# A change to a kernel

A Trainium2 kernel in raw Bass for eight cores. Each change is traced through the code before it is run; then its result is given, and at the end why.

## The inputs

From the reference program:

~~~python
kernel_name = 'mk_recurrent_d1_jaxref_1024_e2ddec'
def setup_inputs(seed: int = 0):
    np.random.seed(seed)
    _w = jnp.asarray
    def _L0_attn_setup():
        import jax, jax.numpy as jnp
        import numpy as np
        D_MODEL = 1024
        N_HEAD = 16
        HEAD_DIM = D_MODEL // N_HEAD
        def _split_heads(x):
            B, L, D = x.shape
            return x.reshape(B, L, N_HEAD, HEAD_DIM).transpose(0, 2, 1, 3)
        key = jax.random.key(seed)
        ks = jax.random.split(key, 11)
        B, L = (1, 2048)
        s = 1.0 / np.sqrt(D_MODEL)
        return {'q': jax.random.normal(ks[0], (B, L, D_MODEL), jnp.float32), 'k': jax.random.normal(ks[1], (B, L, D_MODEL), jnp.float32), 'v': jax.random.normal(ks[2], (B, L, D_MODEL), jnp.float32), 'w_q': jax.random.normal(ks[3], (D_MODEL, D_MODEL), jnp.float32) * s, 'b_q': jax.random.normal(ks[4], (D_MODEL,), jnp.float32) * s, 'w_k': jax.random.normal(ks[5], (D_MODEL, D_MODEL), jnp.float32) * s, 'b_k': jax.random.normal(ks[6], (D_MODEL,), jnp.float32) * s, 'w_v': jax.random.normal(ks[7], (D_MODEL, D_MODEL), jnp.float32) * s, 'b_v': jax.random.normal(ks[8], (D_MODEL,), jnp.float32) * s, 'w_o': jax.random.normal(ks[9], (D_MODEL, D_MODEL), jnp.float32) * s, 'b_o': jax.random.normal(ks[10], (D_MODEL,), jnp.float32) * s}
    _L0_attn_in = _L0_attn_setup()
    def _L0_ffn_setup():
        import jax, jax.numpy as jnp
        import numpy as np
        TOP_K = 8
        CAPACITY = 512
        def _silu(x):
            return x * jax.nn.sigmoid(x)
        key = jax.random.key(seed)
        ks = jax.random.split(key, 7)
        B, S, H, E, I, Is = (2, 1024, 1024, 64, 512, 2048)
        s = 0.05
        return {'hidden_states': jax.random.normal(ks[0], (B, S, H), jnp.float32), 'gate_w': jax.random.normal(ks[1], (H, E), jnp.float32) * s, 'shared_gate_w': jax.random.normal(ks[2], (H, 1), jnp.float32) * s, 'shared_gate_up_w': jax.random.normal(ks[3], (H, 2 * Is), jnp.float32) * s, 'shared_down_w': jax.random.normal(ks[4], (Is, H), jnp.float32) * s, 'expert_gate_up_w': jax.random.normal(ks[5], (E, H, 2 * I), jnp.float32) * s, 'expert_down_w': jax.random.normal(ks[6], (E, I, H), jnp.float32) * s}
    _L0_ffn_in = _L0_ffn_setup()
    _d = {
        "L0_attn_q": _L0_attn_in["q"],
        "L0_attn_k": _L0_attn_in["k"],
        "L0_attn_v": _L0_attn_in["v"],
        "L0_attn_w_q": _L0_attn_in["w_q"],
        "L0_attn_b_q": _L0_attn_in["b_q"],
        "L0_attn_w_k": _L0_attn_in["w_k"],
        "L0_attn_b_k": _L0_attn_in["b_k"],
        "L0_attn_w_v": _L0_attn_in["w_v"],
        "L0_attn_b_v": _L0_attn_in["b_v"],
        "L0_attn_w_o": _L0_attn_in["w_o"],
        "L0_attn_b_o": _L0_attn_in["b_o"],
        "L0_ffn_gate_w": _L0_ffn_in["gate_w"],
        "L0_ffn_shared_gate_w": _L0_ffn_in["shared_gate_w"],
        "L0_ffn_shared_gate_up_w": _L0_ffn_in["shared_gate_up_w"],
        "L0_ffn_shared_down_w": _L0_ffn_in["shared_down_w"],
        "L0_ffn_expert_gate_up_w": _L0_ffn_in["expert_gate_up_w"],
        "L0_ffn_expert_down_w": _L0_ffn_in["expert_down_w"],
    }
    _x0 = _d["L0_attn_q"]
    _d["L0_attn_q"] = jax.random.normal(jax.random.fold_in(jax.random.key(seed), 1), (8, 4096, 1024), dtype=_x0.dtype)
    del _x0
    return _d
~~~

## The kernel

This version passes the check below. Parts that the changes do not touch are left out, as marked.

~~~python
import numpy as np
import ml_dtypes
import concourse.bass as bass
import concourse.mybir as mybir
from concourse.bass import IndirectOffsetOnAxis
from concourse.bass_utils import run_bass_kernel_spmd
F32 = mybir.dt.float32
BF16 = mybir.dt.bfloat16
I32 = mybir.dt.int32
ALU = mybir.AluOpType
AF = mybir.ActivationFunctionType
AXX = mybir.AxisListType.X
D = 1024
T = 32768
TC = 4096
NT = 32
GT = 256
NB = 8
KVL = 2048
NH = 16
# ... lines 21 to 27 stand in the diff
SCRATCH = 16384
EARLY = 12
XW = D // 2 + E
NPB = 6
class Steps:
# ... lines 33 to 37 left out
    def done(self, ins, sem=None):
        sem = self.own if sem is None else sem
        self.counted[sem] = self.counted.get(sem, 0) + 1
        ins.then_inc(sem, 1)
        self.last = (sem, self.counted[sem])
        return self.last
    def settle(self, step=None):
        step = self.last if step is None else step
        if step is not None:
            self.eng.wait_ge(step[0], step[1])
def build_nc():
# ... lines 49 to 68 left out
    d_cm = nc.dram_tensor("cmask", [128, 8], F32, kind="ExternalInput").ap()
    d_am = nc.dram_tensor("amat", [128, 1024], F32, kind="ExternalInput").ap()
    d_out = nc.dram_tensor("out", [TC, D], F32, kind="ExternalOutput").ap()
    d_xn = nc.dram_tensor("xn_scr", [TC + 128, XW], F32, kind="Internal").ap()
    d_xnfm = nc.dram_tensor("xnfm_scr", [D, TC], BF16, kind="Internal").ap()
# ... lines 74 to 80 stand in the diff
    c_id_b = nc.inline_tensor(np.eye(128).astype(ml_dtypes.bfloat16), name="c_id_b")
    c_one_b = nc.inline_tensor(np.ones((128, 128)).astype(ml_dtypes.bfloat16), name="c_one_b")
    c_mean = nc.inline_tensor(np.full((128, 128), 1.0 / D, np.float32), name="c_mean")
    c_tok = nc.inline_tensor((PAY - np.arange(TC)).astype(np.float32).reshape(NT, 128).T.copy(),
                             name="c_tok")
    c_dum = nc.inline_tensor(np.stack([TC + np.arange(128), PAY - TC - np.arange(128)],
                                      axis=1).astype(np.float32), name="c_dum")
    class Alloc:
        def __init__(self, base):
            self.cur = base
        def al(self, name, shape, dtype, align=64):
            itm = {F32: 4, BF16: 2, I32: 4}[dtype]
            per_part = int(np.prod(shape[1:])) * itm
            off = (self.cur + align - 1) // align * align
            self.cur = off + per_part
            return nc.alloc_sbuf_tensor_at(name, list(shape), dtype, offset=off)
    BASE = (nc.sbuf_base + 63) // 64 * 64
    TOP = nc.sbuf_top
    P = Alloc(BASE)
    s_id_f = P.al("s_id_f", [128, 128], F32)
    s_id_b = P.al("s_id_b", [128, 128], BF16)
    s_one_b = P.al("s_one_b", [128, 128], BF16)
# ... lines 103 to 111 left out
    s_dum = P.al("s_dum", [128, 2], F32)
    s_cst = P.al("s_cst", [128, 8], F32)
    s_tokid = P.al("s_tokid", [128, E], I32)
# ... lines 115 to 124 left out
    L_vm = a.al("L_vm", [64, TC], F32)
    s_vm = a.al("s_vm", [64, EARLY // 2 * 128], F32)
    L_a16 = a.al("L_a16", [64, 128], F32)
    L_vld = a.al("L_vld", [128, E], F32)
    L_val = a.al("L_val", [128, E], F32)
    L_tok = a.al("L_tok", [128, E], F32)
# ... lines 131 to 158 left out
    R_v2 = [a.al(f"R_v2{i}", [128, E], F32) for i in range(2)]
# ... lines 160 to 173 stand in the diff
    A_brep = a.al("A_brep", [128, D], F32)
# ... lines 175 to 190 stand in the diff
    a = Alloc(G_base)
# ... lines 192 to 234 left out
    pbC = nc.alloc_psum_tensor("pbC", [128, 512], F32)
    pbD = nc.alloc_psum_tensor("pbD", [128, 512], F32)
    pbE = nc.alloc_psum_tensor("pbE", [128, 512], F32)
    pbF = nc.alloc_psum_tensor("pbF", [128, 512], F32)
    pb = [pbA[:, 0:512], pbA[:, 512:1024], pbB[:, 0:512], pbB[:, 512:1024],
          pbC[:], pbD[:]]
# ... lines 241 to 246 left out
    def sem(name):
        if name not in named:
            named[name] = spare.pop() if spare else nc.alloc_semaphore(name)
        return named[name]
# ... lines 251 to 268 left out
    with nc.Block() as block:
        @block.sync
        def _(sp):
# ... lines 272 to 274 left out
            sp.dma_start(out=s_id_f[:], in_=c_id_f.ap()).then_inc(cst_ld, 16)
            sp.dma_start(out=s_id_b[:], in_=c_id_b.ap()).then_inc(cst_ld, 16)
            sp.dma_start(out=s_one_b[:], in_=c_one_b.ap()).then_inc(cst_ld, 16)
            sp.dma_start(out=s_tok[:], in_=c_tok.ap()).then_inc(cst_ld, 16)
            sp.dma_start(out=s_dum[:], in_=c_dum.ap()).then_inc(cst_ld, 16)
# ... lines 280 to 328 left out
    def stage_route(tag, b_lo, b_hi, tiles, vm):
# ... lines 330 to 358 left out
        with nc.Block() as block:
# ... lines 360 to 455 left out
            def _(act):
                for s in range(last + 1):
# ... lines 458 to 463 left out
                    if s < tiles:
# ... lines 465 to 470 left out
                        act.activation(out=s_rstd[:, s:s + 1], in_=R_lnt[s % 2][:], func=AF.Exp,
                                       scale=-0.5).then_inc(rstd, 1)
# ... lines 473 to 499 left out
            def _(vector):
                dv = Steps(vector, dv_own)
                for s in range(last + 1):
# ... lines 503 to 546 left out
                    if route and o % 2 == 1:
# ... lines 548 to 558 left out
                        dv.done(vector.tensor_reduce(out=R_uo[q][:],
                                                     in_=R_sel8[:].rearrange("p (r e) -> p e r", r=8),
                                                     axis=AXX, op=ALU.add))
# ... lines 562 to 572 left out
                    if s >= 3 and s % 2 == 1 and (s - 3) // 2 < ng:
# ... lines 574 to 598 left out
                        dv.done(vector.reciprocal(out=R_inv[q][:], in_=R_sum[q][:]))
                        dv.settle()
                        if g >= 2:
                            vector.wait_ge(w_st[q], 16 * (g // 2))
                        dv.done(vector.scalar_tensor_tensor(
# ... lines 604 to 610 stand in the diff
        rem_dv = sem(tag + "_rem_dv")
        rem_pe = sem(tag + "_rem_pe")
        vm_st = sem(tag + "_vm_st")
        with nc.Block() as block:
            if first:
                @block.sync
                def _(sp):
                    sp.wait_ge(rem_dv, 1)
                    sp.dma_start(out=d_vm, in_=vm).then_inc(vm_st, 16)
                    sp.wait_ge(vm_st, 16)
# ... lines 621 to 627 stand in the diff
                              L_one[:], start=True, stop=True).then_inc(rem_pe, 1)
# ... lines 629 to 638 stand in the diff
                if first:
                    dv.settle()
                    dv.done(vector.memset(L_one[:], 1.0))
                    dv.done(vector.tensor_reduce(out=L_rem[:], in_=vm, axis=AXX, op=ALU.max))
                    dv.settle()
# ... lines 644 to 657 stand in the diff
                    dv.settle()
                    dv.done(vector.tensor_scalar(out=L_min[:], in0=L_min[:], scalar1=CAP - 0.5,
                                                 scalar2=None, op0=ALU.is_lt))
                    dv.settle()
# ... lines 662 to 667 left out
    def stage_experts(tag):
# ... lines 669 to 681 left out
        with nc.Block() as block:
            @block.gpsimd
            def _(pool):
                pool.wait_ge(y_zeroed, 16 * (TC // 128 + 1))
                for e in range(E + 3):
                    if e < E:
# ... lines 688 to 691 left out
                        pool.indirect_dma_start(
                            out=C_eb[p][:], out_offset=None, in_=d_xn[:, :],
                            in_offset=IndirectOffsetOnAxis(ap=s_tokid[:, e:e + 1], axis=0)).then_inc(gather[p], 16)
# ... lines 695 to 704 left out
                    if e >= 3:
# ... lines 706 to 709 left out
                        pool.indirect_dma_start(
                            out=d_yacc[:, :],
                            out_offset=IndirectOffsetOnAxis(ap=s_tokid[:, o:o + 1], axis=0),
                            in_=C_ebo[o % 2][:], in_offset=None, compute_op=ALU.add).then_inc(sc[o % 2], 16)
# ... lines 714 to 767 left out
            def _(act):
                for e in range(E):
# ... lines 770 to 772 left out
                    act.copy(out=C_ebt[e % 2][:], in_=pbh[0][0:128, 0:1024]).then_inc(tp_cp, 1)
# ... lines 774 to 778 left out
            def _(vector):
                for e in range(E + 2):
                    if e >= 2:
# ... lines 782 to 789 left out
                        vector.tensor_scalar(out=C_ebo[o % 2][:, 512:1024], in0=pb[3][0:128, 0:512],
                                             scalar1=w, scalar2=None, op0=ALU.mult).then_inc(out_dv, 1)
# ... lines 792 to 797 left out
                    if e < E:
                        vector.wait_ge(si, e + 1)
                        if e >= 2:
                            vector.wait_ge(at_pe, e - 1)
# ... lines 802 to 808 stand in the diff
    x_gu_ld = [sem(f"x_gu_ld{i}") for i in range(2)]
# ... lines 810 to 817 stand in the diff
                       .rearrange("(p a) n -> p a n", p=128)).then_inc(x_gu_ld[e % 2], 16)
# ... lines 819 to 822 left out
    NP = NH // 2
# ... lines 824 to 833 stand in the diff
    v_act = sem("kvq_v_act")
    q_dv = sem("kvq_q_dv")
    q_st = [sem(f"kvq_q_st{i}") for i in range(4)]
    ones_pool = sem("kvq_ones")
    with nc.Block() as block:
        @block.gpsimd
        def _(pool):
            def weights(dst, src, done):
                pool.dma_start(out=dst[:].rearrange("p (c n) -> p c n", c=8),
                               in_=src.rearrange("(p c) n -> p c n", p=128)).then_inc(done, 16)
            weights(A_w[0], d_wk, w_ld[0])
# ... lines 845 to 871 stand in the diff
                        m = b * 8 + oc
                        sp.wait_ge(q_dv, m + 1)
                        sp.dma_start(out=d_qs[m * 128:(m + 1) * 128, :],
                                     in_=A_qo[m % 4][:]).then_inc(q_st[m % 4], 16)
            for m in range(56, 64):
                sp.wait_ge(q_dv, m + 1)
                sp.dma_start(out=d_qs[m * 128:(m + 1) * 128, :],
                             in_=A_qo[m % 4][:]).then_inc(q_st[m % 4], 16)
            for i in range(4):
                sp.wait_ge(q_st[i], 16 * 16)
# ... lines 882 to 892 stand in the diff
                    if m >= 4:
# ... lines 894 to 903 left out
                    bank = pb[m % 4]
                    for i in range(8):
# ... lines 906 to 908 left out
                        else:
                            mm = pe.matmul(bank[0:128, 0:512],
                                           src[:, i * 512 + (g // 2) * 128:i * 512 + (g // 2 + 1) * 128],
                                           A_w[1][:, i * D + (g % 2) * 512:i * D + (g % 2 + 1) * 512],
                                           start=(i == 0), stop=(i == 7))
                    mm.then_inc(kvq_pe, 1)
        @block.scalar
# ... lines 916 to 922 stand in the diff
        def _(vector):
            for m in range(128):
                if m < 32 or m >= 64 or m % 2:
                    vector.wait_ge(kvq_pe, m + 1)
                if m < 32:
                    sl, oc = m // 8, m % 8
                    vector.tensor_scalar(out=A_kh[oc][:, sl * 512:(sl + 1) * 512], in0=pb[m % 4][0:128, 0:512],
                                         scalar1=s_bk[:, oc:oc + 1], scalar2=None, op0=ALU.add).then_inc(k_dv, 1)
# ... lines 931 to 937 stand in the diff
                    if q >= 4:
                        vector.wait_ge(q_st[q % 4], 16 * (q // 4))
                    vector.tensor_scalar(out=A_qo[q % 4][:], in0=pb[m % 4][0:128, 0:512],
                                         scalar1=s_bq[:, q % 8:q % 8 + 1], scalar2=None, op0=ALU.add).then_inc(q_dv, 1)
            vector.wait_ge(k_dv, 32)
            vector.wait_ge(v_dv, 16)
    NS = NB * NP
# ... lines 945 to 960 left out
# ... lines 961 to 970 stand in the diff
    s_st = [sem("at_s_st0"), sem("at_s_st1")]
    x_tp = sem("x_tp")
    x_ebt = sem("x_ebt")
    x_gate = sem("x_gate")
    x_up = sem("x_up")
    x_th = sem("x_th")
    x_t1 = sem("x_t1")
    x_act = sem("x_act")
    x_at = sem("x_at")
    x_actT = sem("x_actT")
    x_dn = sem("x_dn")
    x_out = sem("x_out")
    x_add = [sem("x_add0"), sem("x_add1")]
    x_own = sem("x_own")
    fil = [pbE[:], pbF[:]]
    OP0 = 9
    LAST = NS + OP0
# ... lines 988 to 993 stand in the diff
# ... lines 994 to 998 left out
                pool.wait_ge(x_out, 2 * (e + 1))
                if e + 3 < E:
                    expert_rows(pool, e + 3)
                if e:
# ... lines 1003 to 1010 stand in the diff
            for i in range(2):
                pool.wait_ge(x_gu_ld[i], 16 * (E // 2))
                pool.wait_ge(x_dw_ld[i], 16 * (E // 2))
                pool.wait_ge(x_add[i], 16 * (E // 2))
        @block.sync
        def _(sp):
            sp.dma_start(out=A_brep[:], in_=d_bo.broadcast_to([128, D])).then_inc(bo_ld, 16)
            for n in range(2):
                sp.dma_start(out=A_q[n][:], in_=d_qs[n * 128:(n + 1) * 128, :]).then_inc(at_q_ld[n], 16)
            for n in range(LAST + 1):
# ... lines 1021 to 1025 left out
                if n > OP0:
# ... lines 1027 to 1029 left out
                    sp.dma_start(out=d_s[j * 128:(j + 1) * 128, ns * 512:(ns + 1) * 512],
# ... lines 1031 to 1054 stand in the diff
                act.wait_ge(sc_pe, g + 1)
                if g >= NPB:
                    act.wait_ge(av_pe, av_index[((g - NPB) // 16, (g - NPB) % 16)] + 1)
                act.activation(out=A_P[g % NPB][:], in_=(pbA if g % 2 == 0 else pbB)[:, 0:1024], func=AF.Exp,
                               scale=0.125).then_inc(ex_act, 1)
                if g % 16 == 3:
                    e = g // 16
# ... lines 1062 to 1068 stand in the diff
                n, k = g // 16, g % 16
# ... lines 1070 to 1074 left out
                hp = n % NP
                pe.matmul(st[:, 0:512], A_kh[hp][0:64, k * 128:(k + 1) * 128], A_q[n % 3][0:64, :],
                          start=True, stop=True)
                pe.matmul(st[:, 512:1024], A_kh[hp][64:128, k * 128:(k + 1) * 128], A_q[n % 3][64:128, :],
# ... lines 1079 to 1093 stand in the diff
                m = e - 1 - OP0
                if e:
                    pe.wait_ge(x_t1, e)
                if m >= 0:
                    pe.wait_ge(op_dv, m + 1)
# ... lines 1099 to 1107 stand in the diff
                    pe.wait_ge(x_ebt, e + 1)
                    pe.wait_ge(x_gu_ld[e % 2], 16 * (e // 2 + 1))
# ... lines 1110 to 1116 stand in the diff
            def up(e, i0, i1):
# ... lines 1118 to 1124 stand in the diff
            def act_transposed(e):
# ... lines 1126 to 1132 stand in the diff
                    if ns == 0:
                        pe.wait_ge(x_actT, e + 1)
                        pe.wait_ge(x_dw_ld[e % 2], 16 * (e // 2 + 1))
                    elif e + 1 < E:
                        pe.wait_ge(x_ebt, e + 2)
# ... lines 1138 to 1144 stand in the diff
                    mm.then_inc(x_dn, 1)
            def project(n, i0, i1):
                m = n - OP0
# ... lines 1148 to 1154 stand in the diff
                        pe.wait_ge(x_out, 2 * E)
# ... lines 1156 to 1163 left out
            def bias_row(n):
                ns = n - 2
                pe.wait_ge(x_t1, n + 1)
# ... lines 1167 to 1198 left out
        def _(vector):
            dv = Steps(vector, x_own)
# ... lines 1201 to 1223 stand in the diff
                vector.wait_ge(op_pe, m + 1)
                if j:
                    vector.wait_ge(s_st[ns], 16 * j)
                dv.done(vector.tensor_tensor(out=A_s[ns][:], in0=fil[n % 2],
                                             in1=A_brep[:, ns * 512:(ns + 1) * 512], op=ALU.add), op_dv)
            def weigh(e, ns):
                vector.wait_ge(x_dn, 2 * e + ns + 1)
# ... lines 1231 to 1243 stand in the diff
            for n in range(LAST):
                if 1 <= n <= NS:
                    release(n - 1)
                if n < E:
# ... lines 1248 to 1263 stand in the diff
                    ns = n - 2
                    vector.wait_ge(brep_pe, ns + 1)
                    vector.wait_ge(bo_ld, 16)
                    dv.done(vector.tensor_tensor(out=A_brep[:, ns * 512:(ns + 1) * 512], in0=fil[n % 2],
                                                 in1=A_brep[:, ns * 512:(ns + 1) * 512], op=ALU.add), brep_dv)
                if n < E:
# ... lines 1270 to 1280 stand in the diff
            dv.settle()
# ... lines 1282 to 1285 left out
    with nc.Block() as block:
        @block.sync
        def _(sp):
            sp.dma_start(out=A_chk[:], in_=d_den).then_inc(chk_ld, 16)
# ... lines 1290 to 1307 left out
    with nc.If(bad > 0):
        borrow_from(["kvq", "x"])
        with nc.Fori(0, NB) as blk:
# ... lines 1311 to 1325 left out
            with nc.Block() as block:
# ... lines 1327 to 1337 left out
                def _(pe):
                    pe.wait_ge(gd_q, 16)
                    for tt in range(4):
                        for h in range(NH):
# ... lines 1342 to 1351 left out
                            for c in range(2):
                                if 2 * n + c >= 2:
                                    pe.wait_ge(gd_tc, 2 * n + c - 1)
                                for k in range(8):
                                    mm = pe.transpose(pbh[c][0:128, k * 128:(k + 1) * 128],
                                                      G_P[:, (c * 8 + k) * 128:(c * 8 + k + 1) * 128], s_id_b[:])
                                mm.then_inc(gd_tp, 1)
                            pe.wait_ge(gd_tc, 2 * (n + 1))
                            if n:
# ... lines 1361 to 1367 stand in the diff
                        pe.wait_ge(gd_tc, 2 * NH * (tt + 1))
                        for i in range(8):
                            mm = pe.transpose(pbh[0][0:128, i * 128:(i + 1) * 128],
                                              G_o[:, i * 128:(i + 1) * 128], s_id_b[:])
# ... lines 1372 to 1393 left out
                def _(vector):
                    dv = Steps(vector, gd_own)
                    for tt in range(4):
                        for h in range(NH):
# ... lines 1398 to 1400 left out
                            for c in range(4):
                                dv.done(vector.tensor_reduce(out=G_m4[:, c:c + 1], in_=pb[c][0:128, 0:512],
                                                             axis=AXX, op=ALU.max))
# ... lines 1404 to 1444 left out
    with nc.If(left > 0):
# ... lines 1446 to 1448 left out
        with nc.Block() as block:
            @block.sync
            def _(sp):
                sp.dma_start(out=L_vm[:, 0:EARLY // 2 * 128], in_=d_vm).then_inc(left_dv, 16)
# ... lines 1453 to 1460 stand in the diff
    wg_ld = sem("wg_ld")
# ... lines 1462 to 1473 left out
    with nc.Block() as block:
        @block.gpsimd
        def _(pool):
# ... lines 1477 to 1480 left out
            for j in range(NT):
# ... lines 1482 to 1485 left out
                pool.tensor_tensor(out=B_out[p][:], in0=B_ffn[p][:], in1=B_x[p][:],
                                   op=ALU.add).then_inc(s_out, 1)
        @block.sync
        def _(sp):
# ... lines 1490 to 1494 left out
            for j in range(NT):
                p = j % 2
                rows = slice(j * 128, (j + 1) * 128)
                if j >= 2:
                    sp.wait_ge(s_out, j - 1)
                sp.dma_start(out=B_x[p][:], in_=d_x_own[rows, :]).then_inc(row_ld[p], 16)
                sp.dma_start(out=B_s[p][:], in_=d_s[rows, :]).then_inc(row_ld[p], 16)
                sp.dma_start(out=B_y[p][:], in_=d_yacc[rows, :]).then_inc(row_ld[p], 16)
# ... lines 1503 to 1634 left out
~~~

## The check

Each version is built for the chip and then run in the instruction-level simulator with its race detector on. The run must end, and the outputs must be finite and agree with the reference within bounds. A version can fail by a data race, a semaphore race, a deadlock, NaN or inf, wrong values, a read of memory that it has not written, or a refusal by the build. The simulator fills memory that was never written with NaN and refuses most reads of bytes that still belong to an earlier tile.

## Change 1, to the kernel above

~~~diff
--- before.py
+++ after.py
@@ -21,7 +21,7 @@
 E = 64
 K8 = 8
 CAP = 512
-LCAP = 128
+LCAP = 96
 NCORE = 8
 EPS = 1e-5
 PAY = 65536.0
@@ -74,7 +74,6 @@
     d_yacc = nc.dram_tensor("yacc_scr", [TC + 128, D], F32, kind="Internal").ap()
     d_s = nc.dram_tensor("s_scr", [TC, D], F32, kind="Internal").ap()
     d_den = nc.dram_tensor("den_scr", [2 * NB * 8, 512], F32, kind="Internal").ap()
-    d_rec = nc.dram_tensor("rec_scr", [2 * NB * 8, 512], F32, kind="Internal").ap()
     d_vm = nc.dram_tensor("vm_scr", [64, EARLY // 2 * 128], F32, kind="Internal").ap()
     d_qs = nc.dram_tensor("q_scr", [NB * 1024, 512], BF16, kind="Internal").ap()
     c_id_f = nc.inline_tensor(np.eye(128, dtype=np.float32), name="c_id_f")
@@ -160,14 +159,16 @@
     R_top = a.cur
     a = Alloc(ARENA0)
     A_kh = [a.al(f"A_kh{i}", [128, KVL], BF16) for i in range(8)]
-    A_vh = a.al("A_vh", [128, 16 * NH * 65], BF16)
+    A_vh = a.al("A_vh", [128, (16 * NH + 2) * 64], BF16)
     A_wgu = [a.al(f"A_wgu{p}", [128, 8 * D], BF16) for p in range(2)]
     A_wd = [a.al(f"A_wd{p}", [128, 4 * D], BF16) for p in range(2)]
-    A_eb = [a.al(f"A_eb{p}", [128, XW], F32) for p in range(3)]
+    A_eb = [a.al(f"A_eb{p}", [128, XW], F32) for p in range(2)]
+    b = Alloc(a.cur)
+    A_qo = [b.al(f"A_qo{i}", [128, 512], BF16) for i in range(4)]
+    A_eb.append(a.al("A_eb2", [128, XW], F32))
     A_base = a.cur
     A_w = [a.al(f"A_w{i}", [128, 8 * D], BF16) for i in range(2)]
-    A_src = [a.al(f"A_src{i}", [128, 8 * 512], BF16) for i in range(5)]
-    A_qo = [a.al(f"A_qo{i}", [128, 512], BF16) for i in range(4)]
+    A_src = [a.al(f"A_src{i}", [128, 8 * 512], BF16) for i in range(4)]
     A12_top = a.cur
     a = Alloc(A_base)
     A_wo = a.al("A_wo", [128, 8 * D], BF16)
@@ -175,16 +176,16 @@
     G_base = a.cur
     A_q = [a.al(f"A_q{i}", [128, 512], BF16) for i in range(3)]
     A_P = [a.al(f"A_P{i}", [128, 1024], BF16) for i in range(NPB)]
-    A_un = [a.al(f"A_un{i}", [65, 512], F32) for i in range(2)]
-    A_den = a.al("A_den", [128, 8], F32)
-    A_rec = a.al("A_rec", [64, 1024], F32)
+    A_un = a.al("A_un", [128, 512], F32)
+    A_den = a.al("A_den", [128, 512], F32)
+    A_rec = a.al("A_rec", [128, 512], F32)
     A_ot = [a.al(f"A_ot{i}", [128, 8 * 512], BF16) for i in range(2)]
     A_s = [a.al(f"A_s{i}", [128, 512], F32) for i in range(2)]
-    A_ebt = a.al("A_ebt", [128, D], BF16)
+    A_ebt = a.al("A_ebt", [128, 8 * LCAP], BF16)
     A_th = a.al("A_th", [128, 512], F32)
     A_t1 = a.al("A_t1", [128, 512], F32)
     A_act = a.al("A_act", [128, 512], BF16)
-    A_actT = a.al("A_actT", [128, 512], BF16)
+    A_actT = a.al("A_actT", [128, 4 * LCAP], BF16)
     A_ebo = [a.al(f"A_ebo{p}", [128, D], F32) for p in range(2)]
     A_bvr = a.al("A_bvr", [128, 8 * 128], BF16)
     A3_top = a.cur
@@ -604,7 +605,7 @@
                             out=R_W[q][:], in0=R_exm[q][:], scalar=R_inv[q][:], in1=R_sel[q][:],
                             op0=ALU.mult, op1=ALU.mult), w_dv)
                 dv.settle()
-    def stage_lists(tag, vm, first):
+    def stage_lists(tag, vm, n, first):
         round_dv = sem(tag + "_round_dv")
         lists = sem(tag + "_lists")
         ids_pe = sem(tag + "_ids_pe")
@@ -621,7 +622,7 @@
             @block.tensor
             def _(pe):
                 pe.wait_ge(lists, 1)
-                pe.transpose(pb[4][0:128, 0:64], L_a16[:], s_id_f[0:64, 0:64]).then_inc(ids_pe, 1)
+                pe.transpose(pb[4][0:n, 0:64], L_a16[:, 0:n], s_id_f[0:64, 0:64]).then_inc(ids_pe, 1)
                 if first:
                     pe.wait_ge(rem_dv, 1)
                     pe.matmul(pb[5][0:1, 0:1], L_rem[:],
@@ -629,10 +630,10 @@
             @block.vector
             def _(vector):
                 dv = Steps(vector, round_dv)
-                for rd in range(LCAP // K8):
+                for rd in range(n // K8):
                     dv.settle()
                     dv.done(vector.max(out=L_a16[:, rd * 8:(rd + 1) * 8], in_=vm),
-                            lists if rd == LCAP // K8 - 1 else None)
+                            lists if rd == n // K8 - 1 else None)
                     dv.settle()
                     dv.done(vector.match_replace(out=vm, in_to_replace=L_a16[:, rd * 8:(rd + 1) * 8],
                                                  in_values=vm, imm_value=0.0))
@@ -644,14 +645,14 @@
                     dv.done(vector.tensor_scalar(out=L_rem[:], in0=L_rem[:], scalar1=0.5, scalar2=None,
                                                  op0=ALU.is_gt), rem_dv)
                 vector.wait_ge(ids_pe, 1)
-                dv.done(vector.tensor_scalar(out=L_vld[:], in0=pb[4][0:128, 0:64], scalar1=0.5,
+                dv.done(vector.tensor_scalar(out=L_vld[0:n, :], in0=pb[4][0:n, 0:64], scalar1=0.5,
                                              scalar2=None, op0=ALU.is_gt))
-                dv.done(vector.tensor_scalar(out=L_val[:], in0=pb[4][0:128, 0:64], scalar1=-1.0,
-                                             scalar2=s_dum[:, 1:2], op0=ALU.mult, op1=ALU.add))
+                dv.done(vector.tensor_scalar(out=L_val[0:n, :], in0=pb[4][0:n, 0:64], scalar1=-1.0,
+                                             scalar2=s_dum[0:n, 1:2], op0=ALU.mult, op1=ALU.add))
                 dv.settle()
-                dv.done(vector.tensor_tensor(out=L_tok[:], in0=L_val[:], in1=L_vld[:], op=ALU.mult))
+                dv.done(vector.tensor_tensor(out=L_tok[0:n, :], in0=L_val[0:n, :], in1=L_vld[0:n, :], op=ALU.mult))
                 dv.settle()
-                dv.done(vector.tensor_scalar(out=s_tokid[:], in0=L_tok[:], scalar1=s_dum[:, 0:1],
+                dv.done(vector.tensor_scalar(out=s_tokid[0:n, :], in0=L_tok[0:n, :], scalar1=s_dum[0:n, 0:1],
                                              scalar2=None, op0=ALU.add))
                 if first:
                     dv.done(vector.tensor_reduce(out=L_min[:], in_=s_T[0:1, :], axis=AXX, op=ALU.min))
@@ -802,7 +803,7 @@
                         vector.tensor_tensor(out=C_act[e % 2][:], in0=C_sh[e % 2][:],
                                              in1=pb[1][0:128, 0:512], op=ALU.mult).then_inc(act_dv, 1)
     stage_route("route", 0, EARLY, NT, s_vm)
-    stage_lists("list", s_vm[:], True)
+    stage_lists("list", s_vm[:], LCAP, True)
     egu_rows = d_egu.rearrange("e d n -> (e d) n")
     edw_rows = d_edw.rearrange("e d n -> (e d) n")
     x_rows = [sem(f"x_rows{i}") for i in range(3)]
@@ -810,8 +811,8 @@
     x_dw_ld = [sem(f"x_dw_ld{i}") for i in range(2)]
     def expert_rows(pool, e):
         pool.indirect_dma_start(
-            out=A_eb[e % 3][:], out_offset=None, in_=d_xn[:, :],
-            in_offset=IndirectOffsetOnAxis(ap=s_tokid[:, e:e + 1], axis=0)).then_inc(x_rows[e % 3], 16)
+            out=A_eb[e % 3][0:LCAP, :], out_offset=None, in_=d_xn[:, :],
+            in_offset=IndirectOffsetOnAxis(ap=s_tokid[0:LCAP, e:e + 1], axis=0)).then_inc(x_rows[e % 3], 16)
     def expert_gate_up(pool, e):
         pool.dma_start(out=A_wgu[e % 2][:].rearrange("p (a n) -> p a n", a=8),
                        in_=egu_rows[e * D:(e + 1) * D, :]
@@ -824,10 +825,12 @@
     kfm3 = d_kfm.rearrange("(p c) t -> p c t", p=128)
     vfm3 = d_vfm.rearrange("(p c) t -> p c t", p=128)
     xnfm3 = d_xnfm.rearrange("(c p) t -> p c t", p=128)
-    vh4 = A_vh[:].rearrange("p (k h c) -> p k h c", k=16, c=65)
+    vcol = A_vh[:].rearrange("p (b d) -> p b d", d=64)
+    NO = 16 * NH + 2
+    vh4 = vcol[:, 1:1 + 16 * NH, :].rearrange("p (k h) d -> p k h d", k=16)
     w_ld = [sem("kvq_wk_ld"), sem("kvq_wv_ld"), sem("kvq_wq_ld")]
-    src_ld = [sem(f"kvq_src_ld{i}") for i in range(5)]
-    x_src_ld = [sem(f"kvq_x_src_ld{i}") for i in range(5)]
+    src_ld = [sem(f"kvq_src_ld{i}") for i in range(4)]
+    x_src_ld = [sem(f"kvq_x_src_ld{i}") for i in range(4)]
     kvq_pe = sem("kvq_pe")
     k_dv = sem("kvq_k_dv")
     v_dv = sem("kvq_v_dv")
@@ -845,27 +848,27 @@
             for n in range(8):
                 if n == 1:
                     weights(A_w[1], d_wv, w_ld[1])
-                if n >= 5:
-                    pool.wait_ge(kvq_pe, 8 * (n - 4))
+                if n >= 4:
+                    pool.wait_ge(kvq_pe, 8 * (n - 3))
                 src = kfm3[:, :, n * 512:(n + 1) * 512] if n < 4 else vfm3[:, :, (n - 4) * 512:(n - 3) * 512]
-                pool.dma_start(out=A_src[n % 5][:].rearrange("p (c t) -> p c t", c=8),
-                               in_=src).then_inc(src_ld[n % 5], 16)
+                pool.dma_start(out=A_src[n % 4][:].rearrange("p (c t) -> p c t", c=8),
+                               in_=src).then_inc(src_ld[n % 4], 16)
             pool.wait_ge(kvq_pe, 32)
             weights(A_w[0], d_wq, w_ld[2])
             pool.wait_ge(y_zeroed, 16 * (TC // 128 + 1))
-            for e in range(3):
+            for e in range(2):
                 expert_rows(pool, e)
-            for e in range(2):
                 expert_gate_up(pool, e)
                 expert_down(pool, e)
-            pool.memset(vh4[:, :, :, 64:65], 1.0).then_inc(ones_pool, 1)
-            pool.wait_ge(ones_pool, 1)
+            pool.memset(vcol[:, 0:1, :], 1.0).then_inc(ones_pool, 1)
+            pool.memset(vcol[:, 16 * NH + 1:16 * NH + 2, :], 1.0).then_inc(ones_pool, 1)
+            pool.wait_ge(ones_pool, 2)
         @block.sync
         def _(sp):
             for n in range(8, 16):
-                sp.wait_ge(kvq_pe, 8 * (n - 4))
-                sp.dma_start(out=A_src[n % 5][:].rearrange("p (c t) -> p c t", c=8),
-                             in_=xnfm3[:, :, (n - 8) * 512:(n - 7) * 512]).then_inc(x_src_ld[n % 5], 16)
+                sp.wait_ge(kvq_pe, 8 * (n - 3))
+                sp.dma_start(out=A_src[n % 4][:].rearrange("p (c t) -> p c t", c=8),
+                             in_=xnfm3[:, :, (n - 8) * 512:(n - 7) * 512]).then_inc(x_src_ld[n % 4], 16)
                 if n >= 9:
                     b = n - 9
                     for oc in range(8):
@@ -882,11 +885,11 @@
         @block.tensor
         def _(pe):
             for n in range(16):
-                src = A_src[n % 5]
+                src = A_src[n % 4]
                 if n < 8:
-                    pe.wait_ge(src_ld[n % 5], 16 * (n // 5 + 1))
+                    pe.wait_ge(src_ld[n % 4], 16 * (n // 4 + 1))
                 else:
-                    pe.wait_ge(x_src_ld[n % 5], 16 * ((n - 8) // 5 + 1))
+                    pe.wait_ge(x_src_ld[n % 4], 16 * ((n - 8) // 4 + 1))
                 pe.wait_ge(w_ld[0 if n < 4 else 1 if n < 8 else 2], 16)
                 for g in range(8):
                     m = n * 8 + g
@@ -916,7 +919,7 @@
         def _(act):
             for m in range(32, 64, 2):
                 act.wait_ge(kvq_pe, m + 1)
-                act.copy(out=vh4[:, (m - 32) // 2, 0:8, 0:64],
+                act.copy(out=vh4[:, (m - 32) // 2, 0:8, :],
                          in_=pb[m % 4][0:128, 0:512].rearrange("p (h d) -> p h d", h=8)).then_inc(v_act, 1)
             act.wait_ge(v_act, 16)
         @block.vector
@@ -931,7 +934,7 @@
                 elif m < 64:
                     if m % 2 == 0:
                         continue
-                    vector.tensor_copy(out=vh4[:, (m - 32) // 2, 8:16, 0:64],
+                    vector.tensor_copy(out=vh4[:, (m - 32) // 2, 8:16, :],
                                        in_=pb[m % 4][0:128, 0:512].rearrange("p (h d) -> p h d", h=8)).then_inc(v_dv, 1)
                 else:
                     q = m - 64
@@ -961,10 +964,7 @@
     av_pe = sem("at_av_pe")
     un_dv = sem("at_un_dv")
     den_st = sem("at_den_st")
-    den_ld = sem("at_den_ld")
     rec_dv = sem("at_rec_dv")
-    rec_st = sem("at_rec_st")
-    rec_ld = sem("at_rec_ld")
     ot_dv = sem("at_ot_dv")
     op_pe = sem("at_op_pe")
     op_dv = sem("at_op_dv")
@@ -988,6 +988,7 @@
     with nc.Block() as block:
         @block.gpsimd
         def _(pool):
+            expert_rows(pool, 2)
             pool.dma_start(out=A_wo[:].rearrange("p (c n) -> p c n", c=8),
                            in_=d_wo.rearrange("(c p) n -> p c n", p=128)).then_inc(wo_ld, 16)
             for e in range(E):
@@ -1003,8 +1004,8 @@
                     pool.wait_ge(x_add[(e - 1) % 2], 16 * ((e - 1) // 2 + 1))
                 pool.indirect_dma_start(
                     out=d_yacc[:, :],
-                    out_offset=IndirectOffsetOnAxis(ap=s_tokid[:, e:e + 1], axis=0),
-                    in_=A_ebo[e % 2][:], in_offset=None, compute_op=ALU.add).then_inc(x_add[e % 2], 16)
+                    out_offset=IndirectOffsetOnAxis(ap=s_tokid[0:LCAP, e:e + 1], axis=0),
+                    in_=A_ebo[e % 2][0:LCAP, :], in_offset=None, compute_op=ALU.add).then_inc(x_add[e % 2], 16)
             pool.wait_ge(wo_ld, 16)
             for i in range(3):
                 pool.wait_ge(x_rows[i], 16 * len(range(i, E, 3)))
@@ -1031,24 +1032,14 @@
                                  in_=A_s[ns][:]).then_inc(s_st[ns], 16)
                 if 1 <= n <= NS:
                     o = n - 1
-                    sp.wait_ge(un_dv, 2 * (o + 1))
+                    sp.wait_ge(un_dv, 4 * (o + 1))
                     for i in range(2):
                         sp.dma_start(out=d_den[2 * o + i:2 * o + i + 1, :],
-                                     in_=A_un[i][64:65, :]).then_inc(den_st, 16)
-                    sp.wait_ge(den_st, 32 * (o + 1))
-                    sp.dma_start(out=A_den[:], in_=d_den[2 * o:2 * o + 2, :]
-                                 .rearrange("r (a c) -> (r a) c", c=8)).then_inc(den_ld, 16)
-                    sp.wait_ge(rec_dv, o + 1)
-                    sp.dma_start(out=d_rec[2 * o:2 * o + 2, :].rearrange("r (a c) -> (r a) c", c=8),
-                                 in_=A_den[:]).then_inc(rec_st, 16)
-                    sp.wait_ge(rec_st, 16 * (o + 1))
-                    if o:
-                        sp.wait_ge(ot_dv, 2 * o)
-                    sp.dma_start(out=A_rec[:], in_=d_rec[2 * o:2 * o + 2, :]
-                                 .rearrange("(o r) q -> o (r q)", o=1).broadcast_to([64, 1024])).then_inc(rec_ld, 16)
+                                     in_=A_den[64 * i:64 * i + 1, :]).then_inc(den_st, 16)
             m = LAST - OP0
             for i in range(2):
                 sp.wait_ge(s_st[i], 16 * NT)
+            sp.wait_ge(den_st, 32 * NS)
         @block.scalar
         def _(act):
             for g in range(16 * NS):
@@ -1062,7 +1053,7 @@
                     act.wait_ge(x_gate, e + 1)
                     if e:
                         act.wait_ge(x_t1, e)
-                    act.activation(out=A_th[:], in_=fil[e % 2], func=AF.Tanh, scale=0.5).then_inc(x_th, 1)
+                    act.activation(out=A_th[0:LCAP, :], in_=fil[e % 2][0:LCAP, :], func=AF.Tanh, scale=0.5).then_inc(x_th, 1)
         @block.tensor
         def _(pe):
             def scores(g):
@@ -1079,15 +1070,15 @@
                           start=True, stop=True).then_inc(sc_pe, 1)
             def values(n, k):
                 g = 16 * n + k
-                hp = n % NP
+                b0 = 1 + k * NH + 2 * (n % NP)
                 pe.wait_ge(ex_act, g + 1)
                 if k == 0 and n:
-                    pe.wait_ge(un_dv, 2 * n - 1)
-                pe.matmul(pbC[0:65, :], vh4[:, k, 2 * hp, :], A_P[g % NPB][:, 0:512],
+                    pe.wait_ge(un_dv, 4 * n - 2)
+                pe.matmul(pbC[:], vcol[:, b0:NO:NO - 1 - b0, :], A_P[g % NPB][:, 0:512],
                           start=(k == 0), stop=(k == 15))
                 if k == 0 and n:
-                    pe.wait_ge(un_dv, 2 * n)
-                pe.matmul(pbD[0:65, :], vh4[:, k, 2 * hp + 1, :], A_P[g % NPB][:, 512:1024],
+                    pe.wait_ge(un_dv, 4 * n)
+                pe.matmul(pbD[:], vcol[:, 0:b0 + 2:b0 + 1, :], A_P[g % NPB][:, 512:1024],
                           start=(k == 0), stop=(k == 15)).then_inc(av_pe, 1)
             def rows_transposed(e):
                 pe.wait_ge(x_rows[e % 3], 16 * (e // 3 + 1))
@@ -1099,9 +1090,9 @@
                 if 2 <= e - 1 <= 3:
                     pe.wait_ge(brep_dv, e - 2)
                 bank = fil[(e - 1) % 2].bitcast(BF16)
-                rows = A_eb[e % 3][:, 0:D // 2].bitcast(BF16)
+                rows = A_eb[e % 3][0:LCAP, 0:D // 2].bitcast(BF16)
                 for i in range(8):
-                    mm = pe.transpose(bank[:, i * 128:(i + 1) * 128], rows[:, i:D:8], s_id_b[:])
+                    mm = pe.transpose(bank[:, i * LCAP:(i + 1) * LCAP], rows[:, i:D:8], s_id_b[0:LCAP, 0:LCAP])
                 mm.then_inc(x_tp, 1)
             def gate(e, i0, i1):
                 if i0 == 0:
@@ -1110,7 +1101,7 @@
                     if e:
                         pe.wait_ge(x_out, 2 * e - 1)
                 for i in range(i0, i1):
-                    mm = pe.matmul(fil[e % 2], A_ebt[:, i * 128:(i + 1) * 128],
+                    mm = pe.matmul(fil[e % 2][0:LCAP, :], A_ebt[:, i * LCAP:(i + 1) * LCAP],
                                    A_wgu[e % 2][:, i * D:i * D + 512], start=(i == 0), stop=(i == 7))
                 if i1 == 8:
                     mm.then_inc(x_gate, 1)
@@ -1118,7 +1109,7 @@
                 if i0 == 0 and e:
                     pe.wait_ge(x_out, 2 * e)
                 for i in range(i0, i1):
-                    mm = pe.matmul(fil[1 - e % 2], A_ebt[:, i * 128:(i + 1) * 128],
+                    mm = pe.matmul(fil[1 - e % 2][0:LCAP, :], A_ebt[:, i * LCAP:(i + 1) * LCAP],
                                    A_wgu[e % 2][:, i * D + 512:(i + 1) * D], start=(i == 0), stop=(i == 7))
                 if i1 == 8:
                     mm.then_inc(x_up, 1)
@@ -1126,7 +1117,8 @@
                 pe.wait_ge(x_act, e + 1)
                 bank = fil[1 - e % 2].bitcast(BF16)
                 for i in range(4):
-                    mm = pe.transpose(bank[:, i * 128:(i + 1) * 128], A_act[:, i:512:4], s_id_b[:])
+                    mm = pe.transpose(bank[:, i * LCAP:(i + 1) * LCAP], A_act[0:LCAP, i:512:4],
+                                      s_id_b[0:LCAP, 0:LCAP])
                 mm.then_inc(x_at, 1)
             def down(e, ns, i0, i1):
                 if i0 == 0:
@@ -1138,7 +1130,7 @@
                     else:
                         pe.wait_ge(op_dv, e - OP0 + 1)
                 for i in range(i0, i1):
-                    mm = pe.matmul(fil[(1 - e % 2) if ns == 0 else e % 2], A_actT[:, i * 128:(i + 1) * 128],
+                    mm = pe.matmul(fil[(1 - e % 2) if ns == 0 else e % 2][0:LCAP, :], A_actT[:, i * LCAP:(i + 1) * LCAP],
                                    A_wd[e % 2][:, i * D + ns * 512:i * D + (ns + 1) * 512],
                                    start=(i == 0), stop=(i == 3))
                 if i1 == 4:
@@ -1148,7 +1140,7 @@
                 b, tt, ns = m // 8, (m // 2) % 4, m % 2
                 if i0 == 0:
                     if m % 8 == 0:
-                        pe.wait_ge(ot_dv, 2 * NP * (b + 1))
+                        pe.wait_ge(ot_dv, NP * (b + 1))
                     if n < E:
                         pe.wait_ge(x_t1, n + 1)
                     elif n == E:
@@ -1201,23 +1193,22 @@
             def release(n):
                 vector.wait_ge(av_pe, av_index[(n, 15)] + 1)
                 if n:
-                    vector.wait_ge(ot_dv, 2 * n)
+                    vector.wait_ge(ot_dv, n)
                     vector.wait_ge(den_st, 32 * n)
-                dv.done(vector.tensor_copy(out=A_un[0][:], in_=pbC[0:65, :]), un_dv)
-                dv.done(vector.tensor_copy(out=A_un[1][:], in_=pbD[0:65, :]), un_dv)
+                dv.done(vector.tensor_copy(out=A_den[0:64, :], in_=pbC[64:128, :]), un_dv)
+                dv.done(vector.tensor_copy(out=A_un[0:64, :], in_=pbC[0:64, :]), un_dv)
+                dv.done(vector.tensor_copy(out=A_den[64:128, :], in_=pbD[0:64, :]), un_dv)
+                dv.done(vector.tensor_copy(out=A_un[64:128, :], in_=pbD[64:128, :]), un_dv)
             def inverse(n):
-                vector.wait_ge(den_ld, 16 * (n + 1))
-                dv.done(vector.reciprocal(out=A_den[:], in_=A_den[:]), rec_dv)
+                vector.wait_ge(un_dv, 4 * (n + 1))
+                dv.done(vector.reciprocal(out=A_rec[:], in_=A_den[:]), rec_dv)
             def normalise(n):
                 b, hp = n // NP, n % NP
-                vector.wait_ge(rec_ld, 16 * (n + 1))
+                vector.wait_ge(rec_dv, n + 1)
                 if hp == 0 and b >= 2:
                     vector.wait_ge(op_pe, 8 * (b - 1))
-                ot = A_ot[b % 2][:, hp * 512:(hp + 1) * 512]
-                dv.done(vector.tensor_tensor(out=ot[0:64, :], in0=A_un[0][0:64, :], in1=A_rec[:, 0:512],
-                                             op=ALU.mult), ot_dv)
-                dv.done(vector.tensor_tensor(out=ot[64:128, :], in0=A_un[1][0:64, :], in1=A_rec[:, 512:1024],
-                                             op=ALU.mult), ot_dv)
+                dv.done(vector.tensor_tensor(out=A_ot[b % 2][:, hp * 512:(hp + 1) * 512], in0=A_un[:],
+                                             in1=A_rec[:], op=ALU.mult), ot_dv)
             def shift(n):
                 m = n - OP0
                 j, ns = m // 2, m % 2
@@ -1231,13 +1222,14 @@
                 if ns == 0 and e >= 2:
                     vector.wait_ge(x_add[e % 2], 16 * (e // 2))
                 dv.done(vector.tensor_scalar(
-                    out=A_ebo[e % 2][:, ns * 512:(ns + 1) * 512], in0=fil[(1 - e % 2) if ns == 0 else e % 2],
-                    scalar1=A_eb[e % 3][:, D // 2 + e:D // 2 + e + 1], scalar2=None, op0=ALU.mult), x_out)
+                    out=A_ebo[e % 2][0:LCAP, ns * 512:(ns + 1) * 512],
+                    in0=fil[(1 - e % 2) if ns == 0 else e % 2][0:LCAP, :],
+                    scalar1=A_eb[e % 3][0:LCAP, D // 2 + e:D // 2 + e + 1], scalar2=None, op0=ALU.mult), x_out)
             def rows_out(e):
                 vector.wait_ge(x_tp, e + 1)
                 if e:
                     vector.wait_ge(x_up, e)
-                dv.done(vector.tensor_copy(out=A_ebt[:], in_=fil[(e - 1) % 2].bitcast(BF16)), x_ebt)
+                dv.done(vector.tensor_copy(out=A_ebt[:], in_=fil[(e - 1) % 2].bitcast(BF16)[:, 0:8 * LCAP]), x_ebt)
             dv.done(vector.tensor_copy(out=A_bvr[:].rearrange("p (c m) -> p c m", c=8),
                                        in_=s_bvt[:].unsqueeze(2).to_broadcast([128, 8, 128])), bv_dv)
             rows_out(0)
@@ -1248,16 +1240,21 @@
                     vector.wait_ge(x_th, n + 1)
                     if n:
                         dv.settle()
-                    dv.done(vector.scalar_tensor_tensor(out=A_t1[:], in0=A_th[:], scalar=1.0, in1=fil[n % 2],
+                    dv.done(vector.scalar_tensor_tensor(out=A_t1[0:LCAP, :], in0=A_th[0:LCAP, :], scalar=1.0,
+                                                        in1=fil[n % 2][0:LCAP, :],
                                                         op0=ALU.add, op1=ALU.mult), x_t1)
+                if 1 <= n <= NS:
+                    inverse(n - 1)
+                if n < E:
                     vector.wait_ge(x_up, n + 1)
                     if n:
                         vector.wait_ge(x_at, n)
-                    dv.settle()
-                    dv.done(vector.scalar_tensor_tensor(out=A_act[:], in0=A_t1[:], scalar=0.5,
-                                                        in1=fil[1 - n % 2], op0=ALU.mult, op1=ALU.mult), x_act)
+                    vector.wait_ge(x_t1, n + 1)
+                    dv.done(vector.scalar_tensor_tensor(out=A_act[0:LCAP, :], in0=A_t1[0:LCAP, :], scalar=0.5,
+                                                        in1=fil[1 - n % 2][0:LCAP, :], op0=ALU.mult,
+                                                        op1=ALU.mult), x_act)
                 if 1 <= n <= NS:
-                    inverse(n - 1)
+                    normalise(n - 1)
                 if n >= OP0:
                     shift(n)
                 if 2 <= n <= 3:
@@ -1270,11 +1267,9 @@
                     vector.wait_ge(x_at, n + 1)
                     if n:
                         vector.wait_ge(x_dn, 2 * n)
-                    dv.done(vector.tensor_copy(out=A_actT[:], in_=fil[1 - n % 2].bitcast(BF16)[:, 0:512]), x_actT)
+                    dv.done(vector.tensor_copy(out=A_actT[:], in_=fil[1 - n % 2].bitcast(BF16)[:, 0:4 * LCAP]), x_actT)
                     if n + 1 < E:
                         rows_out(n + 1)
-                if 1 <= n <= NS:
-                    normalise(n - 1)
                 if n < E:
                     weigh(n, 0)
                     weigh(n, 1)
@@ -1361,7 +1356,7 @@
                                 pe.wait_ge(gd_o, n)
                             for k in range(16):
                                 mm = pe.matmul(pb[4][0:128, 0:64], G_PT[:, k * 128:(k + 1) * 128],
-                                               vh4[:, k, h, 0:64],
+                                               vh4[:, k, h, :],
                                                start=(k == 0), stop=(k == 15))
                             mm.then_inc(gd_av, 1)
                         pe.wait_ge(gd_o, (tt + 1) * NH)
@@ -1453,8 +1448,8 @@
                 sp.wait_ge(left_dv, 16)
         stage_route("route", EARLY, GT // 4, 0, L_vm)
         clear_stage(["list"])
-        with nc.Fori(0, CAP // LCAP - 1):
-            stage_lists("list", L_vm[:], False)
+        with nc.Fori(0, (CAP - LCAP + 127) // 128):
+            stage_lists("list", L_vm[:], 128, False)
             stage_experts("expert")
             clear_stage(["list", "expert"])
     spare.clear()
~~~

### Trace

1. Hunks in order.
- `LCAP` goes from 128 to 96, and `d_rec` is dropped.
- `A_vh` becomes 258 blocks of 64. `A_qo` moves onto a side allocator `b` that starts where `A_eb2` starts. `A_src` goes from 5 slots to 4.
- `A_un`, `A_den` and `A_rec` become [128,512]. `A_ebt` and `A_actT` shrink.
- `stage_lists` takes a row count `n`, touching `L_a16`, `L_vld`, `L_val`, `L_tok`, `s_tokid`, `pb[4]`.
- `expert_rows` gathers 96 rows.
- `vcol`, `NO` and `vh4` are redefined, with ones in blocks 0 and 257.
- Source waits change to `8 * (n - 3)`, and the semaphores use `n % 4`. The gather for expert 2 moves to the attention block.
- The sync queue loses the reciprocal round trip. `un_dv` counts four per step and `ot_dv` one.
- Expert matmuls, transposes and vector ops run on 96 rows. `inverse` and `normalise` move earlier.
- The leftover loop count is `(CAP - LCAP + 127) // 128`, with n = 128.

2. Do the 96-row lists cover CAP? The first list runs 96/8 = 12 rounds. The leftover loop runs (512-96+127)//128 = 543//128 = 4 trips of 128 rows. 96 + 512 = 608, which is at least 512. Every access to `s_tokid` in the first pass takes `0:LCAP`, and the list writes rows 0:96 before it. In the leftover pass n = 128 writes all rows before `stage_experts` reads them. Nothing unwritten is read.

3. Is the new layout disjoint? XW = 512 + 64 = 576 fp32, so each `A_eb` takes 2304 bytes, an exact multiple of 64. Let X be `a.cur` after `A_eb1`, already 64-aligned.
- `b = Alloc(a.cur)` puts `A_qo[0]` at X..X+1024, `A_qo[1]` at X+1024..2048, `A_qo[2]` at X+2048..3072, `A_qo[3]` at X+3072..4096.
- `a` does not advance with `b`. `A_eb2` takes X..X+2304, so `A_base` = X+2304 and `A_w[0]` starts there.
- The four `A_qo` tiles therefore reach 4096 - 2304 = 1792 bytes into `A_w[0]`. `A_qo[2]` covers bf16 elements 0..383 of `A_w[0]` (its first 128 elements lie before it), and `A_qo[3]` covers elements 384..895.
- The `A_eb2` part of the overlap is separated by the block end: the gather for e = 2 is now the first pool instruction of the attention block, and sync waits `q_st[i]` for 16 * 16 before its block ends.

4. Is `A_w[0]` live while `A_qo` is written? Pool runs `weights(A_w[0], d_wq, w_ld[2])` after `kvq_pe` reaches 32, and the PE waits `w_ld[2]` for n = 8..15. The printed V branch reads `A_w[1]`; the branch for K and Q is left out at 906 to 908. Q comes out as one 128-feature chunk per m (`s_bq[:, q % 8:q % 8 + 1]` is a per-partition bias and the destination is `d_qs[m * 128...]`), so its stationary operand is a 128-column slice of the wq weights. The only place wq is loaded is `A_w[0]`. Chunk i, group oc would be elements i*1024 + oc*128 onward, and for i = 0 groups 0 to 6 cover elements 0..895.

5. Are those writes and reads ordered? Take q = 3 (m = 67). The vector engine waits `kvq_pe` at 68 and then writes `A_qo[3]`, elements 384..895 of `A_w[0]`. The PE after m = 67 goes on to m = 68, group 4, which reads elements 512..639 at i = 0. Its bank is `pb[0]`, last used by m = 64, so its bank wait (left out, under `if m >= 4`) needs only the evacuation of m = 64, `q_dv` at 1. With four banks rotating, nothing printed makes it need `q_dv` at 4. The write of q = 3 and the read of m = 68 have no order between them.
- Middle trip: q = 6 (m = 70) writes `A_qo[2]`, elements 0..383. PE m = 72, group 0, reads elements 0..127 and needs only m = 68 evacuated. Unordered again.
- Independently of timing, from n = 9 on chunk 0 of wq holds Q outputs, so q is also wrong. wq is loaded once and never restored.

6. Source ring of four. n = 4 waits `kvq_pe` at 8, which is n = 0 finished. n = 8 waits 40, which is n = 4 finished. n = 15 waits 96, which is n = 11 finished. PE waits 16*(n//4+1) at n = 7 give 32 on slot 3, loaded twice. For n = 15, (15-8)//4+1 = 2, also matching. The ring closes.

7. Strided value operands. `vcol[:, b0:NO:NO - 1 - b0, :]` at b0 = 1 gives blocks 1 and 257. At b0 = 255 the step is 2 and gives 255 and 257. `0:b0 + 2:b0 + 1` gives 0 and b0+1. Each is 2*64 = 128 columns. `pbC` holds head 2hp in partitions 0 to 63 and its sum in 64 to 127; `pbD` is the reverse. The copies in `release` put each sum beside its head.

8. Attention semaphores. `values` for C waits 4n-2, after the two copies out of `pbC`, and for D waits 4n. `release(n)` waits `ot_dv` n and `den_st` 32n, covering reuse of `A_un`, `A_den` and, through the normalise, `A_rec`. Projection waits NP(b+1) with one `ot_dv` per step. The removed `den_ld`, `rec_st` and `rec_ld` have no remaining printed waits.

9. Expert shapes: the transposes fill 8*96 = 768 bf16 = 1536 bytes of a 2048-byte bank. `A_ebt` and the copy both take 768, `A_actT` and its copy 384. The PE identity slice is 96 by 96, matching 96 input partitions. These close.

10. Weighing: the side allocator lets `A_qo[2]` and `A_qo[3]` lie over live wq weights. The vector writes and PE weight reads are unordered, first around q = 3 against m = 68, before any wrong result leaves the projection. The same overlap would also give wrong q values, but the race detector should meet the unordered pair earlier. The forecast is a data race in SBUF, wrong values being the second possibility.

Verdict before the run: it fails with a data race (chance of passing: 4 in 100).

### Result

The version was refused by the build.

~~~text
AssertionError: matmul: the stationary operand (lhsT) lowers to [[16512, 128], [16384, 2], [1, 64]], which must be a [K, M] pattern with exactly one free dimension (got 3 dims including the partition dim); slice or rearrange lhsT so its free dims merge (the compiler back end: "RHS AP can only have one free dimension")
  line 1611, in kernel: _NC_CACHE = build_nc()
  line 1057, in build_nc: @block.tensor
  line 1174, in _: values(nk[0], nk[1])
  line 1077, in values: pe.matmul(pbC[:], vcol[:, b0:NO:NO - 1 - b0, :], A_P[g % NPB][:, 0:512],
~~~

## Trying a fix

The message prints the stationary operand of the `pbC` matmul in `values` as [[16512, 128], [16384, 2], [1, 64]]: 128 partitions of a row of 258 * 64 = 16512 elements, then two blocks 16384 apart, then 64 columns. Blocks 1 and 257 are (257 - 1) * 64 = 16384 apart, so at `b0` = 1 the two free dims cannot merge. The change's `vcol[:, b0:NO:NO - 1 - b0, :]` set this off, and `vcol[:, 0:b0 + 2:b0 + 1, :]` for `pbD` has the same slip. A repair must supply one contiguous block per matmul: values and ones go separately to partitions 0:64 and 64:128, which keeps the shared ones blocks and the readers of both banks. Trace steps 3 to 5 also hold: `A_qo[2]` and `A_qo[3]` lie over `A_w[0]`, so those two need room after `A_src`.

~~~diff
--- before.py
+++ after.py
@@ -165,9 +165,10 @@
     A_eb = [a.al(f"A_eb{p}", [128, XW], F32) for p in range(2)]
     b = Alloc(a.cur)
-    A_qo = [b.al(f"A_qo{i}", [128, 512], BF16) for i in range(4)]
+    A_qo = [b.al(f"A_qo{i}", [128, 512], BF16) for i in range(2)]
     A_eb.append(a.al("A_eb2", [128, XW], F32))
     A_base = a.cur
     A_w = [a.al(f"A_w{i}", [128, 8 * D], BF16) for i in range(2)]
     A_src = [a.al(f"A_src{i}", [128, 8 * 512], BF16) for i in range(4)]
+    A_qo += [a.al(f"A_qo{i}", [128, 512], BF16) for i in range(2, 4)]
     A12_top = a.cur
     a = Alloc(A_base)
@@ -1075,9 +1076,13 @@
                 if k == 0 and n:
                     pe.wait_ge(un_dv, 4 * n - 2)
-                pe.matmul(pbC[:], vcol[:, b0:NO:NO - 1 - b0, :], A_P[g % NPB][:, 0:512],
+                pe.matmul(pbC[0:64, :], vcol[:, b0, :], A_P[g % NPB][:, 0:512],
+                          start=(k == 0), stop=(k == 15))
+                pe.matmul(pbC[64:128, :], vcol[:, NO - 1, :], A_P[g % NPB][:, 0:512],
                           start=(k == 0), stop=(k == 15))
                 if k == 0 and n:
                     pe.wait_ge(un_dv, 4 * n)
-                pe.matmul(pbD[:], vcol[:, 0:b0 + 2:b0 + 1, :], A_P[g % NPB][:, 512:1024],
+                pe.matmul(pbD[0:64, :], vcol[:, 0, :], A_P[g % NPB][:, 512:1024],
+                          start=(k == 0), stop=(k == 15))
+                pe.matmul(pbD[64:128, :], vcol[:, b0 + 1, :], A_P[g % NPB][:, 512:1024],
                           start=(k == 0), stop=(k == 15)).then_inc(av_pe, 1)
             def rows_transposed(e):
~~~

Each stationary operand now has one free dim of 64. The two groups in a bank occupy different quadrants, so their start flags clear separate bits, and `av_pe` still follows the last matmul. `A_qo[0]` and `A_qo[1]` fill 2048 of the 2304 bytes of `A_eb2`; the other two raise `A12_top` to `A_base` + 67584, below `A3_top` at `A_base` + 80128. Remaining risks are the output start at partition 64 and a hidden fault in the reordered attention stage. A pass is likelier than not. Chance of passing: 77 in 100.

The patched version passed the check.

The pass confirms that 64-column operands build and that outputs from partition 64 give right values. It does not prove the `A_qo` hunks alone, nor was it run on a chip. The patch cures the refusal for the check. It gives up two-block operands, so `values` issues four matmuls instead of two, and half of the `A_qo` overlay. "must supply one contiguous block per matmul" is too narrow: the message asks for one free dim. "Trace steps 3 to 5 also hold" rests on lines 894 to 903 and 906 to 908, left out.

## Why change 1 failed

The rule, for a matmul without `perf_mode=DoubleRow`, comes from the message: a stationary operand has the partition dim and exactly one free dim, so a view of two or more whole blocks passes only where its block step equals the block length. For `pbC` the step is 257 − b0 blocks with b0 odd and at most 255, so at least 2; for `pbD` it is b0 + 1, also at least 2. No trip could pass. Before the change, `vh4[:, k, 2 * hp, :]` left one free dim.

On a chip. The build refuses this version, so no program exists and nothing reaches a chip.

The trace in hindsight. Step 7 went wrong. It quoted the operand, worked out "gives blocks 1 and 257", and closed on "Each is 2*64 = 128 columns". The count and meaning of the columns were checked, but not whether the pattern is a legal stationary operand.

Step 10 then ranked a runtime race first, although a refused build runs nothing.

The overlap of step 3 recounts correctly, and nothing printed orders q = 3 against m = 68. It is a likely second fault: that the PE reads wq from `A_w[0]` there rests on a left-out branch, and no run had the overlap without the refused operand. The patched version lacks it, because `A_qo[2]` and `A_qo[3]` are allocated after `A_src`. Step 5's "from n = 9 on" is slightly late, since groups 4 to 6 of n = 8 can already read overwritten weights.

To carry over. When a change gives a matmul a stationary operand made by a strided block slice, write out its [step, count] list and check that the free dims merge into one, before tracing any race. A correct total of 128 columns does not show it.
